# A change to a kernel

A Trainium2 kernel in raw Bass. Each change is traced through the code before it is run; then its result is given, and at the end why.

## The reference

~~~python
import numpy as np
import jax
import jax.numpy as jnp
def _softmax(x, axis=-1):
    return jax.nn.softmax(x, axis=axis)
def _gelu(x):
    return jax.nn.gelu(x, approximate=True)
def _silu(x):
    return jax.nn.silu(x)
def _sigmoid(x):
    return jax.nn.sigmoid(x)
def _layernorm(x, axis=-1, eps=1e-05):
    m = jnp.mean(x, axis=axis, keepdims=True)
    v = jnp.var(x, axis=axis, keepdims=True)
    return (x - m) / jnp.sqrt(v + eps)
def _scatter_add(tgt, idx, src, axis=0):
    return tgt.at[idx].add(src)
def _segment_sum(src, seg, n):
    return jax.ops.segment_sum(src, seg, n)
kernel_name = 'mk_adj_resnorm_d2_adj_r2_f3fcbd'
def setup_inputs(seed: int=0):
    np.random.seed(seed)
    _w = jnp.asarray
    def _rec_inputs():
        import jax
        import jax.numpy as jnp
        _gk = jax.random.key(seed)
        x = 7.22e-05 + 1 * jax.random.normal(jax.random.fold_in(_gk, 1), (16, 512, 128), jnp.float32)
        _a = jax.random.bernoulli(jax.random.fold_in(_gk, 2), 0.03125, (512, 512))
        _a = jnp.logical_or(_a, jnp.swapaxes(_a, -1, -2))
        _a = jnp.logical_or(_a, jnp.eye(512, dtype=bool))
        _af = _a.astype(jnp.float32)
        _af = _af * jax.random.uniform(jax.random.fold_in(_gk, 3), (512, 512), jnp.float32, 0.05, 0.000976562)
        adj = _af
        return (x, adj)
    x, adj = _rec_inputs()
    def _L0_gnn_setup():
        import jax, jax.numpy as jnp
        import numpy as np
        N_STEPS = 8
        SPATIAL_SCALE = 1.0
        key = jax.random.key(seed)
        ks = jax.random.split(key, 6)
        B, N, D = (32, 512, 128)
        x = jax.random.normal(ks[0], (B, N, D), dtype=jnp.float32)
        adj_mx = jax.random.uniform(ks[1], (N, N), dtype=jnp.float32) / N
        alpha_train = jnp.ones((N,), dtype=jnp.float32)
        w = jnp.eye(D, dtype=jnp.float32) + 0.01 * jax.random.normal(ks[2], (D, D), dtype=jnp.float32)
        d = jax.random.uniform(ks[3], (D,), dtype=jnp.float32)
        fc_in_w = jax.random.normal(ks[4], (D, D), dtype=jnp.float32) * (1.0 / np.sqrt(D))
        fc_in_b = jnp.zeros((D,), dtype=jnp.float32)
        return {'x': x, 'adj_mx': adj_mx, 'alpha_train': alpha_train, 'w': w, 'd': d, 'fc_in_w': fc_in_w, 'fc_in_b': fc_in_b, 'vt': 0}
    _L0_gnn_all = _L0_gnn_setup()
    _L0_gnn_in = {k: v for k, v in _L0_gnn_all.items() if k in ('alpha_train', 'w', 'd', 'fc_in_w', 'fc_in_b')}
    del _L0_gnn_all
    def _L1_gnn_setup():
        import jax, jax.numpy as jnp
        import numpy as np
        B, N, D_IN, HID, D_OUT = (64, 512, 128, 128, 128)
        key = jax.random.key(seed)
        kf, ka, kw1, kw2 = jax.random.split(key, 4)
        features = jax.random.normal(kf, (B, N, D_IN), dtype=jnp.float32)
        A = jax.random.uniform(ka, (N, N), dtype=jnp.float32)
        A = 0.5 * (A + A.T)
        lim1 = float(np.sqrt(6.0 / (D_IN + HID)))
        lim2 = float(np.sqrt(6.0 / (HID + D_OUT)))
        W1 = jax.random.uniform(kw1, (D_IN, HID), minval=-lim1, maxval=lim1, dtype=jnp.float32)
        b1 = jnp.zeros((HID,), jnp.float32)
        W2 = jax.random.uniform(kw2, (HID, D_OUT), minval=-lim2, maxval=lim2, dtype=jnp.float32)
        b2 = jnp.zeros((D_OUT,), jnp.float32)
        return {'features': features, 'A': A, 'W1': W1, 'b1': b1, 'W2': W2, 'b2': b2}
    _L1_gnn_all = _L1_gnn_setup()
    _L1_gnn_in = {k: v for k, v in _L1_gnn_all.items() if k in ('W1', 'b1', 'W2', 'b2')}
    del _L1_gnn_all
    return {'x': x, 'adj': adj, 'L0_gnn_alpha_train': _L0_gnn_in['alpha_train'], 'L0_gnn_w': _L0_gnn_in['w'], 'L0_gnn_d': _L0_gnn_in['d'], 'L0_gnn_fc_in_w': _L0_gnn_in['fc_in_w'], 'L0_gnn_fc_in_b': _L0_gnn_in['fc_in_b'], 'L1_gnn_W1': _L1_gnn_in['W1'], 'L1_gnn_b1': _L1_gnn_in['b1'], 'L1_gnn_W2': _L1_gnn_in['W2'], 'L1_gnn_b2': _L1_gnn_in['b2']}
def reference(x, adj, L0_gnn_alpha_train, L0_gnn_w, L0_gnn_d, L0_gnn_fc_in_w, L0_gnn_fc_in_b, L1_gnn_W1, L1_gnn_b1, L1_gnn_W2, L1_gnn_b2):
    import jax
    import jax.numpy as jnp
    def _L0_gnn_ref(x, adj_mx, alpha_train, w, d, fc_in_w, fc_in_b, vt):
        import jax, jax.numpy as jnp
        import numpy as np
        N_STEPS = 8
        SPATIAL_SCALE = 1.0
        x0 = jax.lax.stop_gradient(x)
        h = jnp.einsum('bnd,ed->bne', x, fc_in_w) + fc_in_b
        alph = jax.nn.sigmoid(alpha_train)[:, None]
        d_clamped = jnp.clip(d, 0.0, 1.0)
        w_eff = w * d_clamped @ w.T
        dt = jnp.float32(SPATIAL_SCALE / N_STEPS)
        def euler_step(h, _):
            ax = jnp.einsum('nm,bmd->bnd', adj_mx, h)
            f = alph * 0.5 * (ax - h) + h @ w_eff - h + x0
            return (h + dt * f, None)
        h, _ = jax.lax.scan(euler_step, h, None, length=N_STEPS)
        return h
    def _L1_gnn_ref(features, A, W1, b1, W2, b2):
        import jax, jax.numpy as jnp
        import numpy as np
        B, N, D_IN, HID, D_OUT = (64, 512, 128, 128, 128)
        deg = jnp.sum(A, axis=0) + jnp.sum(A, axis=1) - jnp.diagonal(A)
        d_inv_sqrt = jnp.where(deg > 0, jax.lax.rsqrt(deg), 0.0)
        L = jnp.diag(deg) - A
        L_norm = d_inv_sqrt[:, None] * L * d_inv_sqrt[None, :]
        _, U = jnp.linalg.eigh(L_norm)
        agg = jnp.einsum('mn,bnd->bmd', U.T, features)
        h = jax.nn.relu(agg @ W1 + b1)
        out = h @ W2 + b2
        return jnp.einsum('nm,bmd->bnd', U, out)
    x = _layernorm(x + _L0_gnn_ref(x, adj, L0_gnn_alpha_train, L0_gnn_w, L0_gnn_d, L0_gnn_fc_in_w, L0_gnn_fc_in_b, 0), axis=-1)
    x = _layernorm(x + _L1_gnn_ref(x, adj, L1_gnn_W1, L1_gnn_b1, L1_gnn_W2, L1_gnn_b2), axis=-1)
    return x
_drawn_inputs = setup_inputs
def setup_inputs(seed=0):
    import zlib
    import numpy as np
    out = dict(_drawn_inputs(seed))
    spreads = {'L0_gnn_alpha_train': (1.0, 0.2),
     'L0_gnn_fc_in_b': (0.0, 0.1),
     'L1_gnn_b1': (0.0, 0.1),
     'L1_gnn_b2': (0.0, 0.1)}
    factors = {}
    for name, (base, spread) in spreads.items():
        noise = np.random.default_rng([zlib.crc32(name.encode()), seed]).standard_normal(out[name].shape)
        drawn = base * np.exp(spread * noise) if base else spread * noise
        out[name] = jnp.asarray(drawn.astype(out[name].dtype))
    for name, factor in factors.items():
        out[name] = (out[name] * factor).astype(out[name].dtype)
    return out
~~~

## The kernel

This version passes the check below. Parts that the changes do not touch are left out, as marked.

~~~python
import math
import numpy as np
import concourse.bass as bass
from concourse import mybir
from contextlib import ExitStack
F32 = mybir.dt.float32
ALU = mybir.AluOpType
ACT = mybir.ActivationFunctionType
AX = mybir.AxisListType
P = 128
N = 512
T = N // P
D = 128
B = 16
C = B * D
STEPS = 8
BINOMIAL = [[math.comb(n, i) for i in range(STEPS + 1)] for n in range(STEPS + 1)]
DT = 1.0 / STEPS
LEVELS = [2, 4, 8, 16, 32, 64, 128, 256, 512]
PACKED = [b for b in LEVELS if b < P]
PRODUCTS_FROM = 32
NORMS_FROM = 292
EPS = 2.0 ** -24
LN_EPS = 1e-5
TINY = 1e-34
BIG = 1024.0
CHAIN = 8
PANEL = 16
SPARK = 1e-16
STEP3 = 3
EULER_GROUPS = 127
EULER_UNITS = 551
STREAMS = {4: (2, 3, 5), 3: (2, 2, 4), 2: (0, 0, 1), 1: (0, 0, 0)}
BY_TENSOR = 5
NEWTON = 5
SAFE = 2.0 ** -12
INV = 7
# ... lines 38 to 60 left out
    def __init__(self, eng, sem):
        self.eng, self.sem, self.n = eng, sem, 0
    def __call__(self, ins):
        self.post(ins)
        self.sync()
    def post(self, ins):
        ins.then_inc(self.sem, 1)
        self.n += 1
    def sync(self):
        self.eng.wait_ge(self.sem, self.n)
    def mark(self, ins):
        self.post(ins)
        return self.n
    def wait(self, number):
        self.eng.wait_ge(self.sem, number)
    def restart(self):
        self.sync()
        self.eng.sem_clear(self.sem)
        self.n = 0
def take(eng, sem):
    eng.wait_ge(sem, 1)
    eng.sem_clear(sem)
def wide(ap, n):
    return ap.unsqueeze(2).broadcast_to([ap.shape[0], ap.shape[1], n])
def eig_gnn(nc, x, adj, alpha, w, d, fcw, fcb, W1, b1, W2, b2, consts, out, stop=99):
    ctx = ExitStack()
    with ctx:
        def sb(name, shape):
            return ctx.enter_context(nc.sbuf_tensor(name, shape, F32))
        def sem(name):
            return ctx.enter_context(nc.semaphore(name))
        ps = [ctx.enter_context(nc.psum_tensor(f"ps{i}", [P, N], F32)) for i in range(8)]
        ident = sb("ident", [P, P + 1])
        iota = sb("iota", [P, N])
        G = sb("G", [P, STEPS, P])
# ... lines 96 to 101 left out
        before = sb("before", [P, T, N])
        notafter = sb("notafter", [P, T, N])
        ones = sb("ones", [P, P])
# ... lines 105 to 122 left out
        A = sb("A", [P, T, N])
        AsT = sb("AsT", [P, T, N])
        UR = sb("UR", [P, 2 * T * N])
        U = UR[:, 0:T * N].rearrange("p (t n) -> p t n", t=T)
# ... lines 127 to 129 left out
        m1 = sb("m1", [P, T, N])
# ... lines 131 to 138 left out
        lam = sb("lam", [P, T])
# ... lines 140 to 245 left out
        unit_variances_ready = sem("unit_variances_ready")
        unit_deviations_ready = sem("unit_deviations_ready")
        back_chain = sem("back_chain")
        result_written = sem("result_written")
        couplings_z_ready = sem("couplings_z_ready")
        z_rows_ready = sem("z_rows_ready")
        coupled_rows_ready = sem("coupled_rows_ready")
        permutation_ready = sem("permutation_ready")
        sorted_rows_ready = sem("sorted_rows_ready")
        sorted_vectors_ready = sem("sorted_vectors_ready")
        z_squares_ready = sem("z_squares_ready")
        z_roots_ready = sem("z_roots_ready")
        basis_ready = sem("basis_ready")
# ... lines 259 to 270 left out
        lanes = sb("lanes", [P, 48, T])
        split = ctx.enter_context(nc.sbuf_tensor("split", [P, 4, 2 * T], BF16))
        blocks = sb("blocks", [P, 6, T])
        rows = [hT[:, i * 540:i * 540 + N + 2] for i in range(15)]
        perm16 = h[:, 1, 0:T * N // 2].bitcast(BF16).rearrange("p (t n) -> p t n", t=T)
        inv = h[:, 0, :].rearrange("p (t n) -> p t n", t=T)
# ... lines 277 to 290 left out
        m2w = h[:, 3, :].rearrange("p (t n) -> p t n", t=T)
        U_row = h[:, 2, N:2 * N]
        own_m = h[:, 2, 2 * N:2 * N + 3 * P].rearrange("p (a b) -> p a b", a=3)
        NPART = 3
        m1w = m1[:, :, :].rearrange("p t n -> p (t n)")
        lnr = hT[:, 4 * N:4 * N + 6 * T * B].rearrange("p (q i) -> p q i", q=6)
        GROUPS = B // 4
        lnu = AsT[:, 0, 0:6 * GROUPS * T * 4].rearrange("p (q u b) -> p q u b", q=6, b=4)
        def back_unit(u):
            grp, m = u // T, u % T
            return grp, m, slice(grp * N, (grp + 1) * N)
        def back_units_at(n):
            grp, m = (n - 6) // 4, (n - 6) % 4
            return [grp * T + m] if n >= 6 and grp < GROUPS - 1 else []
# ... lines 305 to 311 left out
        UT = junk_a[:, :]
        feat = [m3[:, 0, :], m3[:, 1, :]]
        hid = [m3[:, 2, :], m3[:, 3, :]]
        def windows(b):
            wl = max(b, P)
            return [(w, wl, range(w // P, (w + wl) // P)) for w in range(0, N, wl)]
        def window(b, j):
            wl = max(b, P)
            w0 = j * P // wl * wl
            return slice(w0, w0 + wl)
        NOTE = small[:, 23:24]
        S0, RN, Q, RQ, HK, RB, SG, GT, GZ, INVB, NINVB, U1, TMP, P0, BETAQ, RB0, HAL = (small[:, i:i + 1] for i in range(17))
        NA, CY = small[:, 44:49], small[:, 50:52]
        XN, N2, AL = (NA[:, i:i + 1] for i in (2, 3, 4))
        corr, y, z, ucN, tcol, y0, acorr, yq = (c4[:, i, :] for i in range(8))
        MB, SPART, MBS = small[:, 32:33], small[:, 33:34], small[:, 34:36]
        scratch = [junk[:, :], eye[:, :, :].rearrange("p a b -> p (a b)"), leafsel[:, :], iota[:, :]]
        panel_rows = [junk_a[0:2 * PANEL, :], qrow[0:2 * PANEL, :]]
        mats = [A, Vt]
        def tiles_on(k):
            return slice((k + 1) // P, T)
        def window_of(k):
            tp = (k + 1) // P
            return tp, T - tp, (k + 1) % P
        def panels():
            for kb in range(PANEL, N - 1, PANEL):
                tp, n_on, pp = window_of(kb)
                if kb + 3 + n_on < N - 1:
                    yield kb, tp, n_on
# ... lines 341 to 345 left out
        def panel_stage(k):
            kb = k - k % PANEL
            if kb in panel_at and k - kb < 3 + panel_at[kb][2]:
                return (kb, k - kb) + panel_at[kb]
            return None
        def column_of(k, tiles, s):
            return pairs[:, tiles, k, s]
# ... lines 353 to 371 left out
        def euler_units(k):
            return units_of[k]
        SCALES_AT = NORMS_FROM + 2 * T * B + 4
        def takes_norm(k):
            return NORMS_FROM <= k <= NORMS_FROM + 2 * T * B or SCALES_AT + 4 <= k < SCALES_AT + 4 + T * B
        def product_by_tensor(k):
            return window_of(k)[1] == 1 or BY_TENSOR <= window_of(k)[1]
# ... lines 379 to 391 left out
        def _(sp):
            sp.dma_start(m1[:, :, :], adj.rearrange("(j p) n -> p j n", p=P)).then_inc(adj_loaded, 16)
            sp.dma_start(ident[:, :], consts["c_ident"]).then_inc(tables_loaded, 16)
            sp.dma_start(lower[:, :], consts["c_lower"]).then_inc(tables_loaded, 16)
# ... lines 396 to 413 left out
            if stop <= 4:
                sp.wait_ge(new_vectors_stored, len(LEVELS))
                return
            for u in range(GROUPS * T):
# ... lines 418 to 423 left out
        def _(pe):
# ... lines 425 to 437 left out
            def spread(bank, column, t=0):
                for j in range(t, T):
                    last = nc.tensor.transpose(bank[:, j * P:(j + 1) * P], column[:, j:j + 1].broadcast_to([P, P]),
                                               ident[:, 0:P])
                return last
            pe.wait_ge(inverse_roots_ready, 1)
            spread(ps[0], c4[:, 10, :]).then_inc(inverse_roots_row_ready, 1)
            def euler():
# ... lines 446 to 466 left out
                nc.tensor.matmul(ps[6 + n % 2][:, tile(0)], wTd[:, :], wT[:, :], start=True, stop=False)
                nc.tensor.matmul(ps[6 + n % 2][:, tile(0)], ident[:, 0:P], cI[:, :], start=False, stop=True).then_inc(euler_ready, 1)
                n += 1
                yield
# ... lines 471 to 570 left out
            def reflected_product(k):
                tp, n_on, pp = window_of(k)
                if n_on >= 2:
                    pe.wait_ge(z_ready, k + 1)
                    nc.tensor.matmul(ps[4][:, 64:65], ones[:, :], SPART, start=True, stop=True).then_inc(s_ready, 1)
                else:
                    pe.wait_ge(zq_ready, k + 1)
                    nc.tensor.matmul(ps[4][:, 64:66], z[:, 0:1].broadcast_to([P, P]), flat[:, tp, 2 * k:2 * k + 4:3],
                                     start=True, stop=True).then_inc(s_ready, 1)
            def keep_clock(halves):
                for _ in range(halves):
                    nc.tensor.matmul(ps[1][:, 0:2 * P].rearrange("p (a d) -> p a d", a=2), ident[:, 0:P],
                                     ident[:, 0:P].unsqueeze(1).broadcast_to([P, 2, P]), start=True, stop=True)
# ... lines 584 to 593 left out
                def pivot_row():
                    if npend:
                        pe.wait_ge(r_ready, k)
                        nc.tensor.matmul(ps[4][:, 0:2 * npend], over(one), flat[:, tp, 2 * first:2 * k],
                                         start=True, stop=True).then_inc(pivot_row_ready, 1)
# ... lines 599 to 739 left out
            def coupling_rows(li):
                b = LEVELS[li]
                pe.wait_ge(couplings_z_ready, li + 1)
                if b < P:
                    nw = T * b
                    nc.tensor.matmul(ps[0][:, 0:nw], own[:, li, :], own_rhs[:, 0:nw], start=True, stop=True)
                    nc.tensor.matmul(ps[1][:, 0:nw], own[:, li, :], own_rhs[:, nw:2 * nw],
                                     start=True, stop=True).then_inc(z_rows_ready, 1)
                else:
                    spread(ps[0], lam)
                    spread(ps[1], lanes[:, 0, :]).then_inc(z_rows_ready, 1)
# ... lines 751 to 852 left out
            def back(u):
                grp, m, cols = back_unit(u)
                pe.wait_ge(mlp_stored, 4 * grp + 4)
                pe.wait_ge(vectors_t_stored, T)
                if u >= 2:
                    pe.wait_ge(back_stored, 4 * (u - 1))
                for j in range(T):
                    last = nc.tensor.matmul(ps[6 + u % 2][:, :], A[:, j, m * P:(m + 1) * P], h[:, j, cols],
                                            start=(j == 0), stop=(j == T - 1))
                last.then_inc(back_ready, 1)
# ... lines 863 to 985 left out
        def _(act):
# ... lines 987 to 1019 left out
            def euler():
# ... lines 1021 to 1030 left out
                nc.scalar.activation(fcwT[:, :], ps[6 + n % 2][:, tile(1)], ACT.Copy)
                nc.scalar.activation(wTd[:, :], ps[6 + n % 2][:, tile(0)], ACT.Copy, scale=dcol[:, 0:1]).then_inc(euler_stored, 1)
                n += 1
                yield
                for i in range(1, STEPS + 1):
                    act.wait_ge(euler_ready, n + 1)
                    nc.scalar.activation(powers[i], ps[6 + n % 2][:, tile(0)], ACT.Copy, scale=DT if i == 1 else 1.0).then_inc(euler_stored, 1)
                    n += 1
                    yield
# ... lines 1040 to 1101 left out
            for k in range(N - 1):
# ... lines 1103 to 1106 left out
                if n_on > 1:
                    act.wait_ge(x_ready, k + 1)
                    nc.scalar.activation(column_of(k, slice(tp + 1, T), 0), column_of(k, slice(tp + 1, T), 1), ACT.Copy)
                    nc.scalar.activation(pairs[:, tp, k, 0:1], pairs[:, tp, k, 1:2], ACT.Copy, scale=below).then_inc(xm_ready, 1)
                for _ in range(euler_units(k - 1)[2] if k else 0):
                    next(state, None)
# ... lines 1113 to 1123 left out
                if final:
                    nc.scalar.activation(pairs[:, tp, N - 1, 0:1], ident[:, 0:1], ACT.Copy, scale=0.0).then_inc(unit_cleared, 1)
                if k and window_of(k - 1)[0] != tp:
                    nc.scalar.activation(pairs[:, tp - 1, k, 0:1], ident[:, 0:1], ACT.Copy, scale=0.0)
                if not final:
                    after = (k + 2) % P
                    if n_on == 1:
                        act.wait_ge(rq_ready, k + 1)
                        act.wait_ge(y_done, k + 1)
                        nc.scalar.activation(yq[:, 0:1], y[:, 0:1], ACT.Copy, scale=RQ).then_inc(yq_ready, 1)
                    if n_on > 1:
                        act.wait_ge(invb_ready, k + 1)
                        nc.scalar.activation(MB, below, ACT.Copy, scale=INVB).then_inc(mb_ready, 1)
                        act.wait_ge(y_done, k + 1)
                        if after:
                            nc.scalar.activation(tcol[:, 1:n_on], y[:, 1:n_on], ACT.Copy, scale=INVB)
                            act.wait_ge(mb_ready, k + 1)
                            nc.scalar.activation(tcol[:, 0:1], y[:, 0:1], ACT.Identity, scale=MB,
                                                 bias=sparks[:, after, 1:2]).then_inc(t_ready, 1)
                        else:
                            if n_on > 2:
                                nc.scalar.activation(tcol[:, 2:n_on], y[:, 2:n_on], ACT.Copy, scale=INVB)
                            nc.scalar.activation(tcol[:, 1:2], y[:, 1:2], ACT.Identity, scale=INVB,
                                                 bias=sparks[:, 0, 1:2]).then_inc(t_ready, 1)
                        act.wait_ge(rq_ready, k + 1)
                        nc.scalar.activation(yq[:, 0:n_on], y[:, 0:n_on], ACT.Copy, scale=RQ).then_inc(yq_ready, 1)
                    act.wait_ge(u1_ready, k + 1)
                    act.wait_ge(ucn_ready, k + 1)
                    nc.scalar.activation(pairs[:, tp, k, 0:1], ident[:, pp:pp + 1], ACT.Identity, scale=U1,
                                         bias=pairs[:, tp, k, 0:1]).then_inc(u_ready, 1)
                for _ in range(euler_units(k)[1]):
                    next(state, None)
# ... lines 1156 to 1172 left out
            def reflector_copies():
                for s in range(INV):
                    act.wait_ge(bw_ready, s + 1)
                    nc.scalar.activation(WX1, ps[5][:, :], ACT.Copy, scale=-1.0)
                    nc.scalar.activation(WX2, ps[6][:, :], ACT.Copy, scale=-1.0).then_inc(bw_stored, 1)
                    yield
                    act.wait_ge(wbw_ready, s + 1)
# ... lines 1180 to 1182 left out
                for grp in range(T):
# ... lines 1184 to 1187 left out
                    act.wait_ge(wuv_ready, grp + 1)
                    nc.scalar.activation(WX2, ps[6][:, :], ACT.Copy, scale=-1.0).then_inc(wuv_stored, 1)
                    yield
                    act.wait_ge(uwuv_ready, grp + 1)
# ... lines 1192 to 1196 left out
            for li, b in enumerate(LEVELS):
                act.wait_ge(z_squares_ready, li + 1)
                used = slice(1, min(T * b, N) + 1)
                nc.scalar.activation(rows[9][:, used], rows[4][:, used], ACT.Sqrt).then_inc(z_roots_ready, 1)
                act.wait_ge(basis_transposed, li + 1)
                for i in range(T):
                    win = window(b, i)
                    last = nc.scalar.activation(m3[:, i, win], ps[i][:, win], ACT.Copy)
                last.then_inc(basis_t_stored, 1)
                for n in range(NEWTON + 1):
                    act.wait_ge(discriminant_ready, li * (NEWTON + 1) + n + 1)
                    nc.scalar.activation(lanes[:, 43, :], lanes[:, 42, :], ACT.Sqrt).then_inc(discriminant_root_ready, 1)
                    if PRODUCTS_FROM <= b < N:
                        next(copies, None)
                act.wait_ge(square_lengths_ready, li + 1)
                nc.scalar.activation(lanes[:, 30, :], lanes[:, 29, :], ACT.Sqrt).then_inc(lengths_ready, 1)
                act.wait_ge(coefficients_transposed, li + 1)
                for i in range(T):
                    win = window(b, i)
# ... lines 1216 to 1226 left out
            def unit_squares(u):
                grp, m, cols = back_unit(u)
                act.wait_ge(means_ready, u + 1)
                for i in range(4):
                    mine = slice(m * C + grp * N + i * D, m * C + grp * N + (i + 1) * D)
                    nc.scalar.activation(m1w[:, m * N + i * D:m * N + (i + 1) * D], hT[:, mine], ACT.Square, bias=lnu[:, 1, u, i:i + 1],
                                         accum_out=lnu[:, 2, u, i:i + 1]).then_inc(unit_squares_ready, 1)
            def unit_deviation(u):
                act.wait_ge(unit_variances_ready, u + 1)
                nc.scalar.activation(lnu[:, 4, u, :], lnu[:, 3, u, :], ACT.Sqrt).then_inc(unit_deviations_ready, 1)
            for n in range(B + 2):
                if n < B:
                    act.wait_ge(hidden_ready, n + 1)
                    if n >= 2:
                        act.wait_ge(mlp_ready, n - 1)
                    nc.scalar.activation(hid[n % 2], ps[2 + n % 2][:, :], ACT.Relu, bias=b1col[:, 0:1]).then_inc(hidden_stored, 1)
                if 2 <= n < 2 + T:
                    i = n - 2
# ... lines 1245 to 1255 left out
        def _(dve):
            c = Chain(dve, prep_chain)
            nc.vector.memset(ones[:, :], 1.0).then_inc(ones_ready, 1)
            dve.wait_ge(adj_loaded, 16)
            dve.wait_ge(tables_loaded, 16 * 2)
# ... lines 1261 to 1271 left out
            c(ts(pos, deg, 0.0, None, ALU.is_gt))
            ts(dmx, deg, TINY, None, ALU.max).then_inc(degrees_ready, 1)
            dve.wait_ge(degree_roots_ready, 1)
            c(nc.vector.reciprocal(dis, dsq))
# ... lines 1276 to 1306 left out
            def sums(out, tiles, n_on, first, npend, bank, space):
                swapped = bank[:, 0:2 * npend].rearrange("p (l s) -> p l s", s=2)[:, :, ::-1]
                if n_on == 1:
                    return h_.mark(stt(out=space[:, 0:2 * npend].rearrange("p (l s) -> p l s", s=2),
                                       in0=pairs[:, T - 1, first:first + npend, :], scalar=1.0, in1=swapped,
                                       op0=ALU.mult, op1=ALU.mult, accum_out=out[:, 0:1])), None
                mine = space[:, 0:n_on * 2 * npend]
                return h_.mark(tt(mine.rearrange("p (t l s) -> p t l s", t=n_on, s=2), pairs[:, tiles, first:first + npend, :],
                                  swapped.unsqueeze(1).broadcast_to([P, n_on, npend, 2]), ALU.mult)), mine
            def reduced(out, products, n_on):
                number, mine = products
                if n_on == 1:
                    return number
                h_.wait(number)
                return h_.mark(nc.vector.tensor_reduce(out[:, 0:n_on], mine.rearrange("p (t l) -> p t l", t=n_on), AX.X, ALU.add))
# ... lines 1322 to 1346 left out
            def householder(k):
# ... lines 1348 to 1420 left out
                if wide_now:
# ... lines 1422 to 1426 left out
                    h_.wait(has_q)
                    nc.vector.reciprocal(RQ, Q).then_inc(rq_ready, 1)
                    has_ninvb = h_.mark(stt(out=NINVB, in0=P0, scalar=-8.0, in1=RB, op0=ALU.mult, op1=ALU.mult))
                    ts(beta, RN, P0, 2.0, ALU.mult, ALU.mult).then_inc(beta_ready, 1)
# ... lines 1431 to 1433 left out
                else:
# ... lines 1435 to 1440 left out
                    h_.wait(has_q)
                    nc.vector.reciprocal(RQ, Q).then_inc(rq_ready, 1)
                    masks = lower[:, pp:pp + 2][:, ::-1]
                    h_.wait(has_ninvb)
# ... lines 1445 to 1491 left out
            h_.sync()
            nc.vector.tensor_copy(NOTE, ones[:, 0:1]).then_inc(diagonal_ready, 1)
            dve.wait_ge(diagonal_row_ready, 1)
            h_(nc.vector.tensor_copy(drow[:, :], ps[0][:, :]))
            nc.vector.tensor_copy(NOTE, ones[:, 0:1]).then_inc(tridiagonal_ready, 1)
            if stop <= 2:
                return
            def magnitude(out, x):
                return nc.vector.scalar_tensor_tensor(out=out, in0=x, scalar=-1.0, in1=x, op0=ALU.mult, op1=ALU.max)
# ... lines 1501 to 1503 left out
            L = lambda i: lanes[:, i, :]
            U32 = mybir.dt.uint32
            def taken_of(dst, rows_, table, scratch):
                g(tt(scratch, rows_, table, ALU.mult))
                g(nc.vector.tensor_reduce(dst, scratch, AX.X, ALU.add))
            def own_value(dst, src):
                for j in range(T):
                    g.post(stt(out=junk[:, j * P:(j + 1) * P], in0=src[:, j * P:(j + 1) * P], scalar=1.0,
                               in1=ident[:, 0:P], op0=ALU.mult, op1=ALU.mult, accum_out=dst[:, j:j + 1]))
                g.sync()
            sg, ae2, u = qrow, am[:, 0:N], U_row
            ORG = small[:, 20:21]
# ... lines 1516 to 1543 left out
            def triangles_begun():
                dve.wait_ge(gram_ready, 1)
                for grp in range(T):
                    g.post(stt(out=junk[:, grp * P:(grp + 1) * P], in0=ps[7][:, grp * P:(grp + 1) * P], scalar=1.0, in1=ident[:, 0:P],
                               op0=ALU.mult, op1=ALU.mult, accum_out=dg4[:, grp:grp + 1]))
                g.post(tt(WN, gram, four(upper[:, :]), ALU.mult))
                g(tt(WNt, gram, four(lower[:, :]), ALU.mult))
            def triangles_finished():
                g(ts(iv4, dg4, 0.0, None, ALU.is_equal))
                g(stt(out=iv4, in0=dg4, scalar=0.5, in1=iv4, op0=ALU.mult, op1=ALU.add))
                g(nc.vector.reciprocal(iv4, iv4))
                for grp in range(T):
                    g.post(ts(WX[:, grp, :], ident[:, 0:P], iv4[:, grp:grp + 1], None, ALU.mult))
                    g.post(ts(WXt[:, grp, :], ident[:, 0:P], iv4[:, grp:grp + 1], None, ALU.mult))
                g.sync()
                nc.vector.tensor_copy(small[:, 63:64], ones[:, 0:1]).then_inc(triangles_ready, 1)
            four = lambda m: m.unsqueeze(1).broadcast_to([P, T, P])
            gram = ps[7][:, :].rearrange("p (a b) -> p a b", a=T)
            dg4, iv4 = L(46), L(47)
            dve.wait_ge(iota_loaded, 16)
            def couplings_out(li):
                b = LEVELS[li]
                if b < P:
                    nw, z4 = T * b, L(0)
                    lanes_of = lambda i: own_rhs[:, i * nw:(i + 1) * nw].rearrange("p (t c) -> p t c", t=T)
                    table = sel[li].unsqueeze(1).broadcast_to([P, T, b])
                    g.post(tt(lanes_of(0), table, wide(lam[:, :], b), ALU.mult))
                    g(tt(lanes_of(1), table, wide(z4, b), ALU.mult))
                nc.vector.tensor_copy(small[:, 62:63], ones[:, 0:1]).then_inc(couplings_z_ready, 1)
            def spread_out(matrix, lanes_in):
                b = lanes_in.shape[2]
                shape = [P, T, P // b, b]
                li = LEVELS.index(b)
                g(tt(matrix[:, 0:T * P].rearrange("p (t q c) -> p t q c", t=T, c=b), lanes_in.unsqueeze(2).broadcast_to(shape),
                     own[:, li, :].rearrange("p (q c) -> p q c", c=b).unsqueeze(1).broadcast_to(shape), ALU.mult))
            CHANGED = small[:, 28:29]
            changed = dve.alloc_register("changed")
            for li, b in enumerate(LEVELS):
# ... lines 1582 to 1592 left out
                if li == 0:
                    g(nc.vector.tensor_copy(z4, couplings4[:, 0, :]))
                    couplings_out(0)
                    triangles_begun()
                g(nc.vector.memset(edges[:, :, nw + 1:nw + 2], 0.0))
                g.post(nc.vector.memset(rows[7][:, nw + 1:nw + 2], 1.0))
                rho4 = L(11)
                if packed:
                    cuts = ae2[:, cut].rearrange("p (t q) -> p t q", t=T)
                    picked_cuts = junk[:, 0:N // b].rearrange("p (t q) -> p t q", t=T)
                    g(tt(picked_cuts, cuts, own[:, li, 0:P:b].unsqueeze(1).broadcast_to([P, T, P // b]), ALU.mult))
                    g(nc.vector.tensor_reduce(rho4, picked_cuts, AX.X, ALU.add))
                dve.wait_ge(z_rows_ready, li + 1)
# ... lines 1606 to 1659 left out
                if packed:
# ... lines 1661 to 1665 left out
                    g(tt(each(parts16[:, 2 * NPART * nw:(2 * NPART + 1) * nw]), perm, wide(split[:, 3, 0:T], b), ALU.mult))
                nc.vector.tensor_copy(NOTE, ones[:, 0:1]).then_inc(permutation_ready, 1)
                if li == 0:
                    triangles_finished()
# ... lines 1670 to 1684 left out
                def close_pairs(which, d_before, z_before):
                    g.post(tt(t1, ds, d_before, ALU.subtract))
                    g(tt(t2, z2, z_before, ALU.add))
                    g.post(tt(t1, t1, t1, ALU.mult))
                    g(tt(t2, t2, t2, ALU.mult))
                    g.post(tt(t1, t1, z2, ALU.mult))
                    g(tt(each(t2), each(t2), wide(tol2, b), ALU.mult))
                    g(tt(t1, t1, z_before, ALU.mult))
                    g(tt(t1, t1, t2, ALU.is_le))
                    g(tt(which, t1, pv, ALU.mult))
                def rotate_pairs():
                    g.post(nc.vector.tensor_tensor_scan(zz, fl, z2, 0.0, ALU.mult, ALU.add))
                    g(nc.vector.tensor_tensor_scan(w, fl, zd, 0.0, ALU.mult, ALU.add))
                    g(nc.vector.reciprocal(rz, zz))
                    g(tt(t1, w, rz, ALU.mult))
                    g(tt(t1, t1, ds, ALU.subtract))
                    g(tt(t1, t1, fl, ALU.mult))
                    g(tt(dp, t1, ds, ALU.add))
                    close_pairs(newfl, before_of(12), before_of(4))
                    g(tt(t1, newfl, fl, ALU.not_equal))
                    g(nc.vector.tensor_reduce(CHANGED, t1, AX.X, ALU.max))
# ... lines 1706 to 1709 left out
                with dve.If_ne(changed, 0):
                    with dve.Fori(0, CHAIN):
                        g(nc.vector.tensor_copy(fl, newfl))
                        rotate_pairs()
                        g.restart()
                nc.vector.tensor_copy(NOTE, ones[:, 0:1]).then_inc(z_squares_ready, 1)
                dve.wait_ge(z_roots_ready, li + 1)
                zsig, nss = row(5), row(8)
# ... lines 1718 to 1738 left out
                else:
                    for r in range(T):
# ... lines 1741 to 1746 left out
                        g(tt(m2[:, r, most], m2[:, r, most], prod[:, most], ALU.subtract))
                nc.vector.tensor_copy(NOTE, ones[:, 0:1]).then_inc(basis_ready, 1)
                dall = row(12)
                g.post(tt(t1, after_of(7), after_of(7), ALU.mult))
# ... lines 1751 to 1795 left out
                g(tt(g4, g4, nlast, ALU.mult))
                g.post(ts(nact, act4, -1.0, 1.0, ALU.mult, ALU.add))
                g(tt(x1, x1, last4, ALU.mult))
                g(tt(g4, g4, x1, ALU.add))
                g(tt(g4, g4, act4, ALU.mult))
                g(tt(g4, g4, nact, ALU.add))
                g(ts(h4, g4, 0.5, None, ALU.mult))
                wl = b
                Dm = each(flat_of(A[:, :, :])[:, 0:nw]) if packed else A[:, :, 0:b]
                Rm = each(flat_of(inv)[:, 0:nw]) if packed else inv[:, :, 0:b]
                weighted = [each(flat_of(m2w)[:, i * nw:(i + 1) * nw]) for i in range(3)] if packed else []
                all_weighted = flat_of(m2w)[:, 0:3 * nw].rearrange("p (q t) -> p q t", t=b) if packed else None
                def shifted(origin):
                    g(stt(out=far, in0=nact, scalar=-BIG / 3, in1=origin, op0=ALU.mult, op1=ALU.add))
                    if packed:
                        g(tt(Dm, each(dall), wide(far, b), ALU.subtract))
                        g(tt(Dm, Dm, each(pen), ALU.add))
                        return
                    for j in range(T):
                        win = window(b, j)
                        g.post(stt(out=Dm[:, j, :], in0=dall[:, win], scalar=far[:, j:j + 1], in1=pen[:, win],
                                   op0=ALU.subtract, op1=ALU.add))
                    g.sync()
                def secular(at, left, right_gap, keep_bounds):
                    g(tt(Rm, Dm, wide(at, wl), ALU.subtract))
                    g(nc.vector.reciprocal(Rm, Rm))
                    if packed:
                        g(tt(weighted[0], Rm, each(t2), ALU.mult))
                        g(tt(weighted[1], weighted[0], Rm, ALU.mult))
                        g.post(nc.vector.tensor_reduce(lanes[:, 37:39, :].rearrange("p a t -> p (a t)"), all_weighted[:, 0:2 * T, :],
                                                       AX.X, ALU.add))
                    else:
                        for j in range(T):
                            g.post(stt(out=m2w[:, j, 0:wl], in0=Rm[:, j, :], scalar=rho4[:, j:j + 1], in1=zf2[:, window(b, j)],
                                       op0=ALU.mult, op1=ALU.mult, accum_out=sum1[:, j:j + 1]))
                    has_sum1 = g.n
                    g.post(tt(bb, at, way, ALU.mult))
                    if left is not None:
                        g.post(tt(a_, at, left, ALU.add))
                    to_left = at if left is None else a_
                    has_ends = g.n
                    g.wait(has_sum1)
                    if packed:
                        g.post(tt(weighted[2], weighted[1], Rm, ALU.mult))
                    else:
                        for j in range(T):
                            g.post(stt(out=m1[:, j, 0:wl], in0=Rm[:, j, :], scalar=1.0, in1=m2w[:, j, 0:wl],
                                       op0=ALU.mult, op1=ALU.mult, accum_out=sum2[:, j:j + 1]))
                    has_sum2 = g.n
                    g.wait(has_ends)
                    has_side = g.mark(ts(neg, sum1, -1.0, None, ALU.is_lt))
                    g.post(ts(npos, sum1, -1.0, None, ALU.is_ge))
                    g.post(tt(bb, right_gap, bb, ALU.subtract))
                    has_left = g.mark(tt(x2, to_left, way, ALU.mult))
                    g.wait(has_sum2)
                    if packed:
                        g.post(nc.vector.tensor_reduce(sum3, weighted[2], AX.X, ALU.add))
                    else:
                        for j in range(T):
                            g.post(stt(out=m1[:, j, 0:wl], in0=Rm[:, j, :], scalar=1.0, in1=m1[:, j, 0:wl],
                                       op0=ALU.mult, op1=ALU.mult, accum_out=sum3[:, j:j + 1]))
                    has_sum3 = g.n
                    g.wait(has_left)
                    g.post(tt(H, to_left, bb, ALU.mult))
                    has_distances = g.mark(tt(x2, bb, x2, ALU.subtract))
                    g.wait(has_side)
# ... lines 1862 to 1879 left out
                    g(tt(x1, x1, x2, ALU.add))
                    ts(disc, x1, 0.0, None, ALU.max).then_inc(discriminant_ready, 1)
                def moved(at, roots):
                    dve.wait_ge(discriminant_root_ready, roots)
                    g(tt(x1, slp, root, ALU.add))
                    g(ts(x1, x1, TINY, None, ALU.max))
                    g(nc.vector.reciprocal(x1, x1))
                    g(tt(x1, val, x1, ALU.mult))
                    g(stt(out=x1, in0=x1, scalar=-2.0, in1=at, op0=ALU.mult, op1=ALU.add))
                roots_so_far = li * (NEWTON + 1)
                shifted(d4)
                secular(h4, None, g4, False)
                g(tt(side, nlast, act4, ALU.mult))
                g(tt(right, neg, side, ALU.mult))
                g.post(ts(nright, right, -1.0, 1.0, ALU.mult, ALU.add))
                g(tt(neg, neg, right, ALU.subtract))
                g.post(tt(org4, right, nxt4, ALU.mult))
                g(tt(side, nright, d4, ALU.mult))
# ... lines 1898 to 1903 left out
                g.post(stt(out=cut_l, in0=h4, scalar=SAFE, in1=lo, op0=ALU.mult, op1=ALU.add))
                g(stt(out=cut_h, in0=h4, scalar=-SAFE, in1=hi, op0=ALU.mult, op1=ALU.add))
                shifted(org4)
                moved(h4, roots_so_far + 1)
                g(tt(x1, x1, gR, ALU.subtract))
                g(tt(x1, x1, cut_h, ALU.min))
                g(tt(t4, x1, cut_l, ALU.max))
                for n in range(NEWTON):
                    secular(t4, gR, gL, True)
                    g(tt(q16, hi, lo, ALU.subtract))
                    g.post(stt(out=neg, in0=q16, scalar=SAFE, in1=neg, op0=ALU.mult, op1=ALU.mult))
                    g(stt(out=npos, in0=q16, scalar=SAFE, in1=npos, op0=ALU.mult, op1=ALU.mult))
                    g.post(tt(cut_h, hi, neg, ALU.subtract))
                    g.post(tt(cut_l, lo, npos, ALU.add))
                    moved(t4, roots_so_far + n + 2)
                    g(tt(x1, x1, cut_h, ALU.min))
                    g(tt(t4, x1, cut_l, ALU.max))
                g(tt(x1, t4, act4, ALU.mult))
                g(tt(lam[:, :], org4, x1, ALU.add))
                g(tt(Rm, Dm, wide(x1, wl), ALU.subtract))
                g(nc.vector.reciprocal(Rm, Rm))
                vectors = weighted[0] if packed else None
                if packed:
                    g(tt(vectors, Rm, each(zsig), ALU.mult))
                    g(tt(weighted[1], vectors, vectors, ALU.mult))
                    g.post(nc.vector.tensor_reduce(sum1, weighted[1], AX.X, ALU.add))
                else:
                    for j in range(T):
                        win = window(b, j)
                        g(tt(m1[:, j, win], Rm[:, j, :], zsig[:, win], ALU.mult))
                        g.post(stt(out=m2w[:, j, 0:wl], in0=m1[:, j, win], scalar=1.0, in1=m1[:, j, win],
                                   op0=ALU.mult, op1=ALU.mult, accum_out=sum1[:, j:j + 1]))
                g.sync()
                ts(L(29), sum1, TINY, None, ALU.max).then_inc(square_lengths_ready, 1)
                dve.wait_ge(lengths_ready, li + 1)
                g(nc.vector.reciprocal(sum2, L(30)))
# ... lines 1940 to 1963 left out
                if packed:
                    spread_out(flat_of(m1[:, :, :]), vectors)
                nc.vector.tensor_copy(NOTE, ones[:, 0:1]).then_inc(coefficients_ready, 1)
            if stop <= 4:
                return
            def back_sums(u):
                grp, m, cols = back_unit(u)
                dve.wait_ge(back_ready, u + 1)
                for i in range(4):
                    mine = slice(grp * N + i * D, grp * N + (i + 1) * D)
                    stt(out=hT[:, m * C + mine.start:m * C + mine.stop], in0=ps[6 + u % 2][:, i * D:(i + 1) * D], scalar=1.0,
                        in1=xs[:, m, mine], op0=ALU.mult, op1=ALU.add, accum_out=lnu[:, 0, u, i:i + 1]).then_inc(back_stored, 1)
                dve.wait_ge(back_stored, 4 * (u + 1))
                ts(lnu[:, 1, u, :], lnu[:, 0, u, :], -1.0 / D, None, ALU.mult).then_inc(means_ready, 1)
            def unit_variance(u):
                dve.wait_ge(unit_squares_ready, 4 * (u + 1))
                ts(lnu[:, 3, u, :], lnu[:, 2, u, :], 1.0 / D, LN_EPS, ALU.mult, ALU.add).then_inc(unit_variances_ready, 1)
            dve.wait_ge(x_normalised, T * B)
            w_ = Chain(dve, back_chain)
            def unit_result(u):
                grp, m, cols = back_unit(u)
                dve.wait_ge(unit_deviations_ready, u + 1)
                dve.wait_ge(means_ready, u + 1)
                w_(nc.vector.reciprocal(lnu[:, 5, u, :], lnu[:, 4, u, :]))
                for i in range(4):
                    mine = slice(grp * N + i * D, grp * N + (i + 1) * D)
                    ts(xs[:, m, mine], hT[:, m * C + mine.start:m * C + mine.stop], lnu[:, 1, u, i:i + 1], lnu[:, 5, u, i:i + 1],
                       ALU.add, ALU.mult).then_inc(result_ready, 1)
            def back_step(u):
                back_sums(u)
                if u >= 1:
                    unit_variance(u - 1)
                if u >= 2:
                    unit_result(u - 2)
# ... lines 1998 to 2015 left out
_INS = ["x", "adj", "L0_gnn_alpha_train", "L0_gnn_w", "L0_gnn_d", "L0_gnn_fc_in_w", "L0_gnn_fc_in_b",
        "L1_gnn_W1", "L1_gnn_b1", "L1_gnn_W2", "L1_gnn_b2"]
STOP = 99
def kernel(**inputs):
# ... lines 2020 to 2023 left out
    for name in _INS:
        a = np.ascontiguousarray(inputs[name])
        arrays[f"in_{name}"] = a
        args.append(nc.dram_tensor(f"in_{name}", a.shape, mybir.dt.from_np(a.dtype), kind="ExternalInput").ap())
    for name, table in shape_constants().items():
        a = np.ascontiguousarray(table, dtype=np.float32)
        arrays[name] = a
        consts[name] = nc.dram_tensor(name, a.shape, F32, kind="ExternalInput").ap()
    out = nc.dram_tensor("out_0", (B, N, D), F32, kind="ExternalOutput").ap()
# ... lines 2033 to 2036 left out
~~~

## The check

Each version is built for the chip and then run in the instruction-level simulator with its race detector on. The run must end, and the outputs must be finite and agree with the reference within bounds. A version can fail by a data race, a semaphore race, a deadlock, NaN or inf, wrong values, a read of memory that it has not written, or a refusal by the build. The simulator fills memory that was never written with NaN and refuses most reads of bytes that still belong to an earlier tile.

## Change 1, to the kernel above

~~~diff
--- before.py
+++ after.py
@@ -249,6 +249,8 @@
         result_written = sem("result_written")
         couplings_z_ready = sem("couplings_z_ready")
         z_rows_ready = sem("z_rows_ready")
+        points_ready = sem("points_ready")
+        differences_ready = sem("differences_ready")
         coupled_rows_ready = sem("coupled_rows_ready")
         permutation_ready = sem("permutation_ready")
         sorted_rows_ready = sem("sorted_rows_ready")
@@ -320,6 +322,8 @@
             w0 = j * P // wl * wl
             return slice(w0, w0 + wl)
         NOTE = small[:, 23:24]
+        shared_from = sum(b < P for b in LEVELS)
+        points_before = lambda li: (li - shared_from) * (NEWTON + 2)
         S0, RN, Q, RQ, HK, RB, SG, GT, GZ, INVB, NINVB, U1, TMP, P0, BETAQ, RB0, HAL = (small[:, i:i + 1] for i in range(17))
         NA, CY = small[:, 44:49], small[:, 50:52]
         XN, N2, AL = (NA[:, i:i + 1] for i in (2, 3, 4))
@@ -1203,9 +1207,18 @@
                     win = window(b, i)
                     last = nc.scalar.activation(m3[:, i, win], ps[i][:, win], ACT.Copy)
                 last.then_inc(basis_t_stored, 1)
+                def differences(n, at):
+                    act.wait_ge(points_ready, points_before(li) + n + 1)
+                    for j in range(T):
+                        nc.scalar.activation(inv[:, j, 0:b], A[:, j, 0:b], ACT.Identity, scale=-1.0,
+                                             bias=at[:, j:j + 1]).then_inc(differences_ready, 1)
+                if b >= P:
+                    differences(0, lanes[:, 17, :])
                 for n in range(NEWTON + 1):
                     act.wait_ge(discriminant_ready, li * (NEWTON + 1) + n + 1)
                     nc.scalar.activation(lanes[:, 43, :], lanes[:, 42, :], ACT.Sqrt).then_inc(discriminant_root_ready, 1)
+                    if b >= P:
+                        differences(n + 1, lanes[:, 19, :] if n < NEWTON else lanes[:, 33, :])
                     if PRODUCTS_FROM <= b < N:
                         next(copies, None)
                 act.wait_ge(square_lengths_ready, li + 1)
@@ -1596,7 +1609,7 @@
                     triangles_begun()
                 g(nc.vector.memset(edges[:, :, nw + 1:nw + 2], 0.0))
                 g.post(nc.vector.memset(rows[7][:, nw + 1:nw + 2], 1.0))
-                rho4 = L(11)
+                rho4, nrho4 = L(11), blocks[:, 5, :]
                 if packed:
                     cuts = ae2[:, cut].rearrange("p (t q) -> p t q", t=T)
                     picked_cuts = junk[:, 0:N // b].rearrange("p (t q) -> p t q", t=T)
@@ -1799,6 +1812,8 @@
                 g(tt(g4, g4, x1, ALU.add))
                 g(tt(g4, g4, act4, ALU.mult))
                 g(tt(g4, g4, nact, ALU.add))
+                if not packed:
+                    g.post(ts(nrho4, rho4, -1.0, None, ALU.mult))
                 g(ts(h4, g4, 0.5, None, ALU.mult))
                 wl = b
                 Dm = each(flat_of(A[:, :, :])[:, 0:nw]) if packed else A[:, :, 0:b]
@@ -1816,9 +1831,17 @@
                         g.post(stt(out=Dm[:, j, :], in0=dall[:, win], scalar=far[:, j:j + 1], in1=pen[:, win],
                                    op0=ALU.subtract, op1=ALU.add))
                     g.sync()
-                def secular(at, left, right_gap, keep_bounds):
-                    g(tt(Rm, Dm, wide(at, wl), ALU.subtract))
-                    g(nc.vector.reciprocal(Rm, Rm))
+                def reciprocals(n):
+                    for j in range(T):
+                        dve.wait_ge(differences_ready, T * (points_before(li) + n) + j + 1)
+                        g.post(nc.vector.reciprocal(Rm[:, j, :], Rm[:, j, :]))
+                def secular(n, at, left, right_gap, keep_bounds):
+                    if packed:
+                        g(tt(Rm, Dm, wide(at, wl), ALU.subtract))
+                        g(nc.vector.reciprocal(Rm, Rm))
+                    else:
+                        reciprocals(n)
+                        g.sync()
                     if packed:
                         g(tt(weighted[0], Rm, each(t2), ALU.mult))
                         g(tt(weighted[1], weighted[0], Rm, ALU.mult))
@@ -1826,7 +1849,7 @@
                                                        AX.X, ALU.add))
                     else:
                         for j in range(T):
-                            g.post(stt(out=m2w[:, j, 0:wl], in0=Rm[:, j, :], scalar=rho4[:, j:j + 1], in1=zf2[:, window(b, j)],
+                            g.post(stt(out=m2w[:, j, 0:wl], in0=Rm[:, j, :], scalar=nrho4[:, j:j + 1], in1=zf2[:, window(b, j)],
                                        op0=ALU.mult, op1=ALU.mult, accum_out=sum1[:, j:j + 1]))
                     has_sum1 = g.n
                     g.post(tt(bb, at, way, ALU.mult))
@@ -1839,7 +1862,7 @@
                         g.post(tt(weighted[2], weighted[1], Rm, ALU.mult))
                     else:
                         for j in range(T):
-                            g.post(stt(out=m1[:, j, 0:wl], in0=Rm[:, j, :], scalar=1.0, in1=m2w[:, j, 0:wl],
+                            g.post(stt(out=m1[:, j, 0:wl], in0=Rm[:, j, :], scalar=-1.0, in1=m2w[:, j, 0:wl],
                                        op0=ALU.mult, op1=ALU.mult, accum_out=sum2[:, j:j + 1]))
                     has_sum2 = g.n
                     g.wait(has_ends)
@@ -1852,7 +1875,7 @@
                         g.post(nc.vector.tensor_reduce(sum3, weighted[2], AX.X, ALU.add))
                     else:
                         for j in range(T):
-                            g.post(stt(out=m1[:, j, 0:wl], in0=Rm[:, j, :], scalar=1.0, in1=m1[:, j, 0:wl],
+                            g.post(stt(out=m1[:, j, 0:wl], in0=Rm[:, j, :], scalar=-1.0, in1=m1[:, j, 0:wl],
                                        op0=ALU.mult, op1=ALU.mult, accum_out=sum3[:, j:j + 1]))
                     has_sum3 = g.n
                     g.wait(has_left)
@@ -1886,9 +1909,17 @@
                     g(nc.vector.reciprocal(x1, x1))
                     g(tt(x1, val, x1, ALU.mult))
                     g(stt(out=x1, in0=x1, scalar=-2.0, in1=at, op0=ALU.mult, op1=ALU.add))
+                def moved_to(n):
+                    if packed or n == NEWTON:
+                        g(tt(t4, x1, cut_l, ALU.max))
+                    else:
+                        tt(t4, x1, cut_l, ALU.max).then_inc(points_ready, 1)
+                        dve.wait_ge(points_ready, points_before(li) + n + 2)
                 roots_so_far = li * (NEWTON + 1)
                 shifted(d4)
-                secular(h4, None, g4, False)
+                if not packed:
+                    nc.vector.tensor_copy(NOTE, ones[:, 0:1]).then_inc(points_ready, 1)
+                secular(0, h4, None, g4, False)
                 g(tt(side, nlast, act4, ALU.mult))
                 g(tt(right, neg, side, ALU.mult))
                 g.post(ts(nright, right, -1.0, 1.0, ALU.mult, ALU.add))
@@ -1907,9 +1938,9 @@
                 moved(h4, roots_so_far + 1)
                 g(tt(x1, x1, gR, ALU.subtract))
                 g(tt(x1, x1, cut_h, ALU.min))
-                g(tt(t4, x1, cut_l, ALU.max))
+                moved_to(0)
                 for n in range(NEWTON):
-                    secular(t4, gR, gL, True)
+                    secular(n + 1, t4, gR, gL, True)
                     g(tt(q16, hi, lo, ALU.subtract))
                     g.post(stt(out=neg, in0=q16, scalar=SAFE, in1=neg, op0=ALU.mult, op1=ALU.mult))
                     g(stt(out=npos, in0=q16, scalar=SAFE, in1=npos, op0=ALU.mult, op1=ALU.mult))
@@ -1917,11 +1948,18 @@
                     g.post(tt(cut_l, lo, npos, ALU.add))
                     moved(t4, roots_so_far + n + 2)
                     g(tt(x1, x1, cut_h, ALU.min))
-                    g(tt(t4, x1, cut_l, ALU.max))
-                g(tt(x1, t4, act4, ALU.mult))
-                g(tt(lam[:, :], org4, x1, ALU.add))
-                g(tt(Rm, Dm, wide(x1, wl), ALU.subtract))
-                g(nc.vector.reciprocal(Rm, Rm))
+                    moved_to(n + 1)
+                if packed:
+                    g(tt(x1, t4, act4, ALU.mult))
+                    g.post(tt(lam[:, :], org4, x1, ALU.add))
+                    g(tt(Rm, Dm, wide(x1, wl), ALU.subtract))
+                    g(nc.vector.reciprocal(Rm, Rm))
+                else:
+                    tt(x1, t4, act4, ALU.mult).then_inc(points_ready, 1)
+                    dve.wait_ge(points_ready, points_before(li) + NEWTON + 2)
+                    g.post(tt(lam[:, :], org4, x1, ALU.add))
+                    reciprocals(NEWTON + 1)
+                    g.sync()
                 vectors = weighted[0] if packed else None
                 if packed:
                     g(tt(vectors, Rm, each(zsig), ALU.mult))
~~~

### Trace

1. The diff, in order.
- Two semaphores are added, `points_ready` and `differences_ready`.
- `shared_from` counts levels with b < 128. `points_before(li)` is `(li - shared_from) * (NEWTON + 2)`.
- ACT gains `differences(n, at)`. For b >= 128 it writes `inv[:, j, 0:b]` from `A[:, j, 0:b]` with scale -1 and bias `at`, over four tiles.
- DVE gains `nrho4 = blocks[:, 5, :]`, filled with -rho4 in unpacked levels.
- `secular` takes n. Unpacked levels now call `reciprocals(n)`, and the three `stt` sums take `nrho4`, -1.0 and -1.0.
- `moved_to(n)` replaces the writes of `t4`. A `NOTE` copy posts the first point.
- The final difference for the vectors also moves to ACT in unpacked levels, on `x1`.

2. Count of points. `LEVELS` has six entries below 128, so `shared_from` is 6 and li = 6, 7, 8 give 0, 7, 14. In one level DVE posts the `NOTE` copy (1), `moved_to(0)` to `moved_to(4)` (5), and `tt(x1, t4, act4)` (1), 7 in all. `moved_to(5)` takes the `n == NEWTON` branch and uses `g`. The DVE waits are `n + 2`, so 2 to 6, then `NEWTON + 2` = 7. ACT waits for `n + 1`: 1 for the call outside the loop, then 2 to 7. All agree. The last level ends at 21.

3. Count of differences. Each call posts 4. `reciprocals(n)` waits for `T * (points_before(li) + n) + j + 1`. At li = 6: n = 0 waits 1 to 4, n = 3 waits 13 to 16, n = 6 waits 25 to 28. At li = 8, n = 6: 4*(14+6) = 80, so 81 to 84. Only ACT increments this semaphore and only DVE increments the other. No clear is added.

4. Can the two queues block each other? ACT at n = 0 has done differences(0), then waits for discriminant 1. DVE posts that at the end of `secular(0, ...)`, whose inputs are ready. ACT posts the root, then waits for point 2. DVE passes `moved(h4, ...)` with that root and posts the point. A middle trip, n = 3: root 4, then point 5 from `moved_to(3)`, which follows `moved` on the same root. The last, n = 5: root 6, then point 7 after `moved_to(5)`. `next(copies, None)` now comes after that wait; DVE reaches point 7 without anything printed that depends on those copies. The copies' bodies are partly left out. The cycle is not closed on any printed line.

5. Does ACT overwrite `inv` while DVE still reads it? The last readers in `secular` are the sum3 instructions. They are posted in `g`, and the later `g(tt(x1, x1, x2, ALU.add))` waits for the full count before the discriminant and before the next point. Those reads are complete before `points_ready` rises.

6. Does DVE rewrite `A` while ACT reads it? `shifted(org4)` writes `Dm`. Before it, `reciprocals(0)` waited for four differences, so all reads of `A` by differences(0) were complete. In the other direction, `shifted` ends with `g.sync()`, and point 1 or point 2 comes after it. Ordered both ways.

7. The bias columns. ACT reads lanes 17, 19 and 33 where DVE uses `h4`, `t4` and `x1`; the definitions of those names are left out. If they match, `t4` and `x1` are not rewritten before their four differences have been awaited. `x1` is next written by `moved`, later than `reciprocals(n)`. The last `x1` stays unchanged until `reciprocals(NEWTON + 1)` has waited. Same-engine reads of `t4` wait on `points_ready`, which its own write increments, so no stale read arises.

8. `nrho4`: posted, then `g(ts(h4, ...))` waits for it, so it is ready before `secular(0)`. Any other users of `blocks[:, 5, :]` are left out. ACT operands are SBUF fp32 with a [P, 1] bias, and ACTIVATE computes func(scale * in + bias), so they are legal.

9. Values. Before, `Rm = Dm - at`. ACT now gives `-A + at`, which is `at - Dm`. After the reciprocal, Rm' = -Rm. With `nrho4`, m2w = (-Rm)(-rho)zf2, the old value, so sum1 is right. Then m1 = (-Rm)(-1)m2w is the old value, and sum3 is the same again. The root search is therefore unaffected.

10. The vectors also read Rm. `reciprocals(NEWTON + 1)` gives Rm' = 1/(x1 - Dm), where the old branch gave 1/(Dm - x1). The next line is `g(tt(m1[:, j, win], Rm[:, j, :], zsig[:, win], ALU.mult))`, with no new sign. So the unpacked m1 is the negative of the old. The squares in `sum1` hide it: `square_lengths_ready` and the lengths are positive and unchanged. `reciprocal(sum2, L(30))` keeps the positive factor.

11. Does the flip cancel over levels? A parent vector is the sum over k of Q_k z_k/(D_k - x), with z taken from rows of Q. Negating a child column negates Q_k and z_k together, so the parent does not see it. Flips at 128 and 256 drop out for columns that are active in the parent, but the one made at 512 has no parent. The active columns of the final U are negated; deflated columns come by another route.

12. Does the sign of a column matter in the result? The reference computes `U @ (relu(U.T x W1 + b1) @ W2 + b2)`. The kernel has ACT `Relu` on `ps[2 + n % 2]`, then the second product. With u negated, relu(a) becomes relu(-a), and after the multiplication by -u the contribution is min(a, 0) in place of max(a, 0), apart from the bias. That is finite and large, and the final layernorm does not remove it.

13. Could a later line restore the sign? The lines after `reciprocal(sum2, L(30))` are left out, but the diff does not touch them, and the packed branch still passes the old sign through the same level code. Only a normalisation that ignores the incoming sign would save it. A signed `zsig` is carried all through, which suggests that the sign comes from the formula itself. No printed line fixes it again.

14. Weighing. The handshake counts close, and the buffers are ordered by `points_ready` and `differences_ready`. Any unseen uses of `blocks` row 5 and the total of semaphores are lesser risks. The fault met on every schedule is the sign of the unpacked `Rm` at the vector product: secular sums were compensated, the vectors were not. The forecast is a run that ends with finite outputs that differ from the reference.

Verdict before the run: it gives wrong values (chance of passing: 14 in 100).

### Result

The version gave wrong values.

~~~text
output 0 (16, 512, 128): relative error 7.646e-01 (under 2e-2 is asked for); farthest at (8, 40, 55): 2.110090970993042 for -2.614027976989746
~~~

## Trying a fix

Steps 10 to 12 found it: the unpacked `Rm` reaches the `zsig` product negated, and the flip made at b = 512 passes through `ACT.Relu`. A finite relative error of 7.646e-01, with 2.11 against -2.61 at (8, 40, 55), fits that.

~~~diff
--- before.py
+++ after.py
@@ -1969,5 +1969,6 @@
                     for j in range(T):
                         win = window(b, j)
-                        g(tt(m1[:, j, win], Rm[:, j, :], zsig[:, win], ALU.mult))
+                        g(stt(out=m1[:, j, win], in0=Rm[:, j, :], scalar=-1.0, in1=zsig[:, win],
+                              op0=ALU.mult, op1=ALU.mult))
                         g.post(stt(out=m2w[:, j, 0:wl], in0=m1[:, j, win], scalar=1.0, in1=m1[:, j, win],
                                    op0=ALU.mult, op1=ALU.mult, accum_out=sum1[:, j:j + 1]))
~~~

The factor -1.0 gives the unpacked vectors their old sign at all three levels, and the packed branch is untouched. The instruction still increments `g` once, so no count moves, and no space is added. What remains is a second fault behind the first: a left-out reader of the negated `Rm`, a wrong bias lane, or another use of row 5 of `blocks`. None is visible, so a pass is likely. Chance of passing: 88 in 100.

The patched version passed the check.

The run confirms the sign: with `scalar=-1.0` in the `stt` on `zsig`, the check passes. The patch cures the fault, adds no order and gives up no part of the change; the differences stay on ACT. The pass does not show whether the flips at 128 and 256 would have cancelled, since the patch mends all three levels at once. The patched version was not run on a chip.

## Why change 1 failed

The rule comes from the code: a shared value may change sign only if each odd use of it is compensated or the sign cancels before the result. ACT writes `inv` with `scale=-1.0` and `bias=at[:, j:j + 1]`, and the Trainium skill's ScalarE page gives an ACTIVATE as func(scale * in + bias). Before the change, `tt(Rm, Dm, wide(x1, wl), ALU.subtract)` gave the vectors their sign directly. A chip would compute the same wrong sign (not run), since the fault is arithmetic.

The trace in hindsight. The forecast was right. Steps 9, 10 and 12 decided it, and they hold. Two sentences of step 7 are false. First, `moved` is not the next writer of `x1`, since `secular` already writes it in `g(tt(x1, x1, x2, ALU.add))`. That write also comes after `reciprocals(n)`, so the step's ordering still holds. Second, not every read of `t4` waits on `points_ready`: `moved_to(NEWTON)` writes it through `g`, which orders the read in `tt(x1, t4, act4, ALU.mult)`, so that read is not stale either. Step 7 rested on left-out definitions of `h4`, `t4` and `x1`. Step 11, on flips cancelling at 128 and 256, and step 13, on no later sign fix, rested on left-out lines. The patched version keeps the handshake and the `blocks` row and changes only this sign. Its pass settles the doubts on the bias columns, `blocks[:, 5, :]`, the copies after the wait and the semaphore total, as far as the check goes.

To carry over. When a change flips the sign of a shared intermediate, list every reader of it, the last use after the loop included, and check each odd use for its compensating factor or for a later cancellation; a squared length will not reveal a missed one.
